# A change to a kernel

A Trainium2 kernel in raw Bass. Each change is traced through the code before it is run; then its result is given, and at the end why.

## The inputs

From the reference program:

~~~python
kernel_name = 'mk_sandwich_d1_jaxref_r4_7fc7d1'
_drawn_inputs = setup_inputs
def setup_inputs(seed: int=0):
    np.random.seed(seed)
    _w = jnp.asarray
    def _L0_attn_setup():
        import jax, jax.numpy as jnp
        import numpy as np
        B, S, D = (2, 512, 256)
        H = 16
        HD = D // H
        SCALE = HD ** (-0.5)
        key = jax.random.key(seed)
        ks = jax.random.split(key, 9)
        init = lambda k, shape: jax.random.normal(k, shape, dtype=jnp.float32) * (1.0 / np.sqrt(shape[-1]))
        return {'x': jax.random.normal(ks[0], (B, S, D), dtype=jnp.float32), 'wq': init(ks[1], (D, D)), 'bq': jnp.zeros((D,), jnp.float32), 'wk': init(ks[2], (D, D)), 'bk': jnp.zeros((D,), jnp.float32), 'wv': init(ks[3], (D, D)), 'bv': jnp.zeros((D,), jnp.float32), 'wo': init(ks[4], (D, D)), 'bo': jnp.zeros((D,), jnp.float32)}
    _L0_attn_in = _L0_attn_setup()
    def _L0_ffn_setup():
        import jax, jax.numpy as jnp
        import numpy as np
        TOP_K = 2
        key = jax.random.key(seed)
        ks = jax.random.split(key, 6)
        B, S, D, E = (8, 1024, 256, 8)
        s = 1.0 / np.sqrt(D)
        return {'x': jax.random.normal(ks[0], (B, S, D), dtype=jnp.float32), 'Wr': jax.random.normal(ks[1], (D, E), dtype=jnp.float32) * s, 'br': jnp.zeros((E,), dtype=jnp.float32), 'W1': jax.random.normal(ks[2], (E, D, D), dtype=jnp.float32) * s, 'b1': jnp.zeros((E, D), dtype=jnp.float32), 'W2': jax.random.normal(ks[3], (E, D, D), dtype=jnp.float32) * s, 'b2': jnp.zeros((E, D), dtype=jnp.float32)}
    _L0_ffn_in = _L0_ffn_setup()
    _d = {'L0_attn_x': _L0_attn_in['x'], 'L0_attn_wq': _L0_attn_in['wq'], 'L0_attn_bq': _L0_attn_in['bq'], 'L0_attn_wk': _L0_attn_in['wk'], 'L0_attn_bk': _L0_attn_in['bk'], 'L0_attn_wv': _L0_attn_in['wv'], 'L0_attn_bv': _L0_attn_in['bv'], 'L0_attn_wo': _L0_attn_in['wo'], 'L0_attn_bo': _L0_attn_in['bo'], 'L0_ffn_Wr': _L0_ffn_in['Wr'], 'L0_ffn_br': _L0_ffn_in['br'], 'L0_ffn_W1': _L0_ffn_in['W1'], 'L0_ffn_b1': _L0_ffn_in['b1'], 'L0_ffn_W2': _L0_ffn_in['W2'], 'L0_ffn_b2': _L0_ffn_in['b2']}
    _x0 = _d['L0_attn_x']
    _d['L0_attn_x'] = jax.random.normal(jax.random.fold_in(jax.random.key(seed), 1), (4, 2048, 256), dtype=_x0.dtype)
    del _x0
    return _d
def setup_inputs(seed=0):
    import zlib
    import numpy as np
    out = dict(_drawn_inputs(seed))
    spreads = {'L0_attn_bq': (0.0, 0.1),
     'L0_attn_bk': (0.0, 0.1),
     'L0_attn_bv': (0.0, 0.1),
     'L0_attn_bo': (0.0, 0.1),
     'L0_ffn_br': (0.0, 0.1),
     'L0_ffn_b1': (0.0, 0.1),
     'L0_ffn_b2': (0.0, 0.1)}
    factors = {}
    for name, (base, spread) in spreads.items():
        noise = np.random.default_rng([zlib.crc32(name.encode()), seed]).standard_normal(out[name].shape)
        drawn = base * np.exp(spread * noise) if base else spread * noise
        out[name] = jnp.asarray(drawn.astype(out[name].dtype))
    for name, factor in factors.items():
        out[name] = (out[name] * factor).astype(out[name].dtype)
    return out
~~~

## The kernel

This version passes the check below. Parts that the changes do not touch are left out, as marked.

~~~python
from contextlib import ExitStack
import concourse.bass as bass
from concourse import mybir
F32 = mybir.dt.float32
BF16 = mybir.dt.bfloat16
I32 = mybir.dt.int32
ALU = mybir.AluOpType
ACT = mybir.ActivationFunctionType
AX = mybir.AxisListType
P = 128
B, S, D = 4, 2048, 256
H, HD = 16, 16
E = 8
KD = D // P
CH = 512
TT = CH // P
NC = S // CH
NT = S // P
HG = 4
NG = H // HG
VW = 32
EPS = 1e-5
SCALE = float(HD) ** -0.5
NEG = -1e30
SLOTS = [(0, 0), (0, 1), (1, 0), (0, 2), (1, 1), (2, 0)]
KR = HD * len(SLOTS)
class Chain:
    def __init__(self, eng, sem, base):
        self.eng, self.sem, self.base, self.n = eng, sem, base, 0
    def mark(self, ins):
        self.n += 1
        ins.then_inc(self.sem, 1)
    def wait(self):
        self.eng.wait_ge(self.sem, self.base + self.n)
LN_MARKS = 4
class LayerNorm:
    def __init__(self, nc, sb, name):
        self.nc = nc
        self.stats = sb(name + "_stats", [P, TT, 6], F32)
        self.tmp = sb(name + "_tmp", [P, 4, TT], F32)
        self.mean = sb(name + "_mean", [P, TT], F32)
        self.var = sb(name + "_var", [P, TT], F32)
        self.std = sb(name + "_std", [P, TT], F32)
        self.rstd = sb(name + "_rstd", [P, TT], F32)
    def variance(self, chain, src, var_done):
# ... lines 46 to 54 left out
        v.scalar_tensor_tensor(out=tmp[:, 3, :], in0=tmp[:, 0, :], scalar=float(D // 4), in1=tmp[:, 0, :],
                               op0=ALU.mult, op1=ALU.mult)
        chain.mark(v.tensor_scalar(self.mean[:, :], tmp[:, 2, :], 0.5, None, ALU.mult))
        chain.wait()
        v.tensor_tensor(self.var[:, :], tmp[:, 3, :], tmp[:, 1, :], ALU.add).then_inc(var_done, 1)
    def root(self, eps, std_done):
        self.nc.scalar.activation(self.std[:, :], self.var[:, :], ACT.Sqrt, bias=eps[:, 0:1],
                                  scale=1.0 / D).then_inc(std_done, 1)
    def normalise(self, chain, src, dst):
        v = self.nc.vector
        chain.mark(v.reciprocal(self.rstd[:, :], self.std[:, :]))
        chain.wait()
        for t in range(TT):
            last = v.tensor_scalar(dst[:, t], src[:, t], self.mean[:, t:t + 1], self.rstd[:, t:t + 1],
                                   ALU.subtract, ALU.mult)
        return last
class Constants:
    IDENT, EPS_SET, BUILT = 2, 3, 6 + E
    LOADS = 4
    def __init__(self, nc, ctx):
        def sb(name, shape, dt):
            return ctx.enter_context(nc.sbuf_tensor(name, shape, dt))
# ... lines 77 to 86 left out
        self.set = ctx.enter_context(nc.semaphore("const_set"))
        self.loaded = ctx.enter_context(nc.semaphore("const_loaded"))
    def build_first(self, pool):
        self.nc.gpsimd.memset(self.ident[:, :], 0.0).then_inc(self.set, 1)
        pool.wait_ge(self.set, 1)
        self.nc.gpsimd.affine_select(out=self.ident[:, :], in_=self.ident[:, :], compare_op=ALU.not_equal,
                                     fill=1.0, base=0, pattern=[[-1, P]], channel_multiplier=1
                                     ).then_inc(self.set, 1)
        self.nc.gpsimd.memset(self.eps[:, :], EPS).then_inc(self.set, 1)
    def build_rest(self, pool):
        self.nc.gpsimd.memset(self.above[:, :], 0.0).then_inc(self.set, 1)
        pool.wait_ge(self.set, 4)
        self.nc.gpsimd.tensor_copy(self.identb[:, :], self.ident[:, :]).then_inc(self.set, 1)
        self.nc.gpsimd.affine_select(out=self.above[:, :], in_=self.above[:, :], compare_op=ALU.is_ge, fill=NEG,
                                     base=0, pattern=[[-1, P]], channel_multiplier=1).then_inc(self.set, 1)
        for e in range(E):
            pool.wait_ge(self.set, 6 + e)
            self.nc.gpsimd.memset(self.place[:, e:e + 1], float(e - E)).then_inc(self.set, 1)
    def load(self, sp, ins):
        sp.dma_start(self.wo[:, :], ins["wo"].rearrange("(k p) n -> p k n", p=P)).then_inc(self.loaded, 16)
        sp.dma_start(self.wr[:, :], ins["wr"].rearrange("(k p) n -> p k n", p=P)).then_inc(self.loaded, 16)
        sp.dma_start(self.bo[:, :], ins["bo"].partition_broadcast(P)).then_inc(self.loaded, 16)
        sp.dma_start(self.br[:, :], ins["br"].unsqueeze(0)).then_inc(self.loaded, 16)
class Groups:
    LOADS = 2 * len(SLOTS) + 2
    def __init__(self, nc, ctx, qk_scr, v_scr):
        self.nc, self.qk_scr, self.v_scr = nc, qk_scr, v_scr
        self.qT = ctx.enter_context(nc.sbuf_tensor("g_qT", [P, 2, HG, S], BF16))
        self.kT = ctx.enter_context(nc.sbuf_tensor("g_kT", [P, 2, HG, S], BF16))
        self.vS = ctx.enter_context(nc.sbuf_tensor("g_v", [P, 2, NT, HG * VW], F32))
        self.loaded = [ctx.enter_context(nc.semaphore(f"g_loaded{p}")) for p in range(2)]
    def write_ones(self, done):
        self.nc.gpsimd.memset(self.kT[KR:KR + 1, :, :, :], 1.0).then_inc(done, 1)
    def load(self, sp, at, g):
        for t, buf in enumerate((self.qT, self.kT)):
            for s, slot in enumerate(SLOTS):
                sp.dma_start(buf[s * HD:(s + 1) * HD, g],
                             self.qk_scr[t, slot[t], bass.ds(at * HG * HD, HG * HD), :]
                             .rearrange("(h d) n -> d h n", d=HD)).then_inc(self.loaded[g], 16)
        for t in range(0, NT, NT // 2):
            sp.dma_start(self.vS[:, g, t:t + NT // 2], self.v_scr[bass.ds(at, 1), t * P:(t + NT // 2) * P]
                         .rearrange("a (t p) n -> p (a t) n", p=P)).then_inc(self.loaded[g], 16)
def stage_a(nc, ins, qk_scr, v_scr, consts, groups, shared):
    with ExitStack() as ctx:
        def sb(name, shape, dt):
            return ctx.enter_context(nc.sbuf_tensor(name, shape, dt))
        def pb(name, shape, dt):
            return ctx.enter_context(nc.psum_tensor(name, shape, dt))
        def sem(name):
            return ctx.enter_context(nc.semaphore(name))
# ... lines 137 to 169 left out
        STORES = 2 * KD + NG
        x_t = ins["x"].rearrange("b (c t p) d -> (b c) p t d", p=P, t=TT)
        block = ctx.enter_context(nc.Block())
        def batches(eng, body):
            with eng.Fori(0, B - 1) as b:
                body(b, False)
            body(B - 1, True)
        @block.sync
        def _(sp):
            sp.dma_start(x_sb[:, 0], x_t[0]).then_inc(x_ld[0], 16)
            for i, name in enumerate(("wq", "wk", "wv")):
                sp.dma_start(w[:, i], ins[name].rearrange("(k p) n -> p k n", p=P)).then_inc(w_ld, 16)
            with nc.allow_non_contiguous_dma(reason="512 words of bias"):
                for i, name in enumerate(("bq", "bk")):
                    sp.dma_start(bqk[:, i], ins[name].rearrange("(k p) -> p k", p=P)).then_inc(w_ld, 16)
            sp.dma_start(bvb[:, :], ins["bv"].partition_broadcast(P)).then_inc(w_ld, 16)
            sp.dma_start(x_sb[:, 1], x_t[1]).then_inc(x_ld[1], 16)
            def body(b, last):
                for c in range(NC):
                    n = b * NC + c
                    p = c % 2
                    if not (last and c >= NC - 3):
                        sp.wait_ge(xn_done, n + 2)
                        load_x(n + 3, 1 - p)
                    sp.wait_ge(chunk_done, n + 1 + 1)
                    for t in range(2):
                        for m in range(KD):
                            sp.dma_start(qk_scr[t, :, bass.ds(b * D + m * P, P), c * CH:(c + 1) * CH]
                                         .rearrange("s p n -> p s n"),
                                         parts[:, p, t * KD + m]).then_inc(stored[p], 16)
                    for g in range(NG):
                        sp.dma_start(v_scr[bass.ds(b * NG + g, 1), c * CH:(c + 1) * CH, :]
                                     .rearrange("a (t p) n -> p (a t) n", p=P),
                                     v_sb[:, p, :, g * HG * VW:(g + 1) * HG * VW]).then_inc(stored[p], 16)
                    if last and c == 0:
                        for q in range(2):
                            sp.wait_ge(stored[q], 16 + 16 * STORES * NC // 2)
                        groups.load(sp, 0, 0)
            def load_x(n, p):
                sp.dma_start(x_sb[:, p], x_t[bass.ds(n, 1)].rearrange("a p t d -> p (a t) d")).then_inc(x_ld[p], 16)
            sp.wait_ge(xn_done, 1)
            load_x(2, 0)
            batches(sp, body)
            for p in range(2):
                sp.wait_ge(stored[p], 16 + 16 * STORES * B * NC // 2)
            consts.load(sp, ins)
        @block.gpsimd
        def _(pool):
            consts.build_first(pool)
            nc.gpsimd.memset(v_sb[:, :, :, :], 0.0).then_inc(v_set, 1)
            pool.wait_ge(v_set, 1)
            nc.gpsimd.memset(v_sb[:, :, :, :].rearrange("p b t (h e) -> p (b t h) e", e=VW)[:, :, HD:HD + 1],
                             1.0).then_inc(v_set, 1)
            pool.wait_ge(v_set, 2)
            groups.write_ones(v_set)
            pool.wait_ge(v_set, 3)
            consts.build_rest(pool)
        @block.vector
        def _(v):
            def variance(b, c):
                chain = Chain(v, chain_s, (b * NC + c) * LN_MARKS)
                v.wait_ge(x_ld[c % 2], (b * 2 + c // 2 + 1) * 16)
                ln.variance(chain, x_sb[:, c % 2], var_done)
                return chain
            def normalise(chain, b, c):
                v.wait_ge(std_done, b * NC + c + 1)
                ln.normalise(chain, x_sb[:, c % 2], xn[:, c % 2]).then_inc(xn_done, 1)
            def body(b, last):
                for c in range(NC):
                    n = b * NC + c
                    p = c % 2
                    after = (b, c + 2) if c + 2 < NC else None if last else (b + 1, c + 2 - NC)
                    if after:
                        chain = variance(*after)
                    v.wait_ge(chunk_done, n + 1)
                    v.wait_ge(hi_done, n + 1)
                    nc.vector.tensor_tensor(rest[:, :, :], full[:, :, :], parts[:, p, :, 0],
                                            ALU.subtract).then_inc(rest_done, 1)
                    if after:
                        normalise(chain, *after)
                    v.wait_ge(mid_done, n + 1)
                    nc.vector.tensor_tensor(parts[:, p, :, 2], rest[:, :, :], parts[:, p, :, 1], ALU.subtract)
                    v.wait_ge(v_done, n + 1)
                    for t in range(0, TT, 2):
                        ins_ = nc.vector.tensor_tensor(
                            v_sb[:, p, t:t + 2].rearrange("p t (h e) -> p t h e", e=VW)[:, :, :, 0:HD],
                            psV[:, t:t + 2].rearrange("p t (h e) -> p t h e", e=HD),
                            bvb[:, :].rearrange("p (h e) -> p h e", e=HD).unsqueeze(1).to_broadcast([P, 2, H, HD]),
                            ALU.add)
                    ins_.then_inc(chunk_done, 1)
# ... lines 260 to 262 left out
            v.wait_ge(w_ld, 6 * 16)
            nc.vector.tensor_scalar(bqs[:, :], bqk[:, 0], SCALE, None, ALU.mult).then_inc(b_scaled, 1)
            batches(v, body)
        @block.scalar
        def _(act):
            def root(b, c):
                act.wait_ge(var_done, b * NC + c + 1)
                ln.root(consts.eps, std_done)
            def copy_xT(b, c):
                act.wait_ge(turned, b * NC + c + 1)
                nc.scalar.copy(xT[:, c % 2], psT[:, :, :]).then_inc(xT_done, 1)
            def body(b, last):
                for c in range(NC):
                    n = b * NC + c
                    p = c % 2
                    after = None if last and c == NC - 1 else (b, c + 1) if c + 1 < NC else (b + 1, 0)
                    for i in range(2 * KD):
                        act.wait_ge(qk_done, n * 2 * KD + i + 1)
                        t, m = divmod(i, KD)
                        nc.scalar.activation(full[:, i], psQK[:, i], ACT.Identity,
                                             bias=bqs[:, m:m + 1] if t == 0 else bqk[:, 1, m:m + 1],
                                             scale=SCALE if t == 0 else 1.0).then_inc(full_s, 1)
                    if after:
                        copy_xT(*after)
                    act.wait_ge(stored[p], 16 + (b * 2 + c // 2) * 16 * STORES)
                    act.wait_ge(full_s, (n + 1) * 2 * KD)
                    nc.scalar.copy(parts[:, p, :, 0], full[:, :, :]).then_inc(hi_done, 1)
                    if c + 2 < NC:
                        root(b, c + 2)
                    elif not last:
                        root(b + 1, c + 2 - NC)
                    act.wait_ge(rest_done, n + 1)
                    nc.scalar.copy(parts[:, p, :, 1], rest[:, :, :]).then_inc(mid_done, 1)
            act.wait_ge(consts.set, consts.EPS_SET)
            for p in range(2):
                act.sem_inc(stored[p], 16)
            root(0, 0)
            root(0, 1)
            copy_xT(0, 0)
            act.wait_ge(b_scaled, 1)
            batches(act, body)
        @block.tensor
        def _(pe):
            def turn(b, c):
                pe.wait_ge(xn_done, b * NC + c + 1)
                for k in range(KD):
                    for t in range(TT):
                        ins_ = nc.tensor.transpose(psT[:, k, t * P:(t + 1) * P], xn[:, c % 2, t, k * P:(k + 1) * P],
                                                   ident[:, :])
                ins_.then_inc(turned, 1)
            def body(b, last):
                for c in range(NC):
                    n = b * NC + c
                    p = c % 2
                    pe.wait_ge(xT_done, n + 1)
                    for i in range(2 * KD):
                        t, m = divmod(i, KD)
                        for k in range(KD):
                            ins_ = nc.tensor.matmul(psQK[:, i], w[:, t, k, m * P:(m + 1) * P], xT[:, p, k],
                                                    start=(k == 0), stop=(k == KD - 1))
                        ins_.then_inc(qk_done, 1)
                    if c + 1 < NC:
                        turn(b, c + 1)
                    elif not last:
                        turn(b + 1, 0)
                    pe.wait_ge(chunk_done, n + 1)
                    for t in range(TT):
                        for k in range(KD):
                            ins_ = nc.tensor.matmul(psV[:, t], xT[:, p, k, t * P:(t + 1) * P], w[:, 2, k],
                                                    start=(k == 0), stop=(k == KD - 1))
                    ins_.then_inc(v_done, 1)
            pe.wait_ge(consts.set, consts.IDENT)
            pe.wait_ge(w_ld, 6 * 16)
            pe.sem_inc(chunk_done, 1)
            turn(0, 0)
            batches(pe, body)
GK = sum(TT * (c + 1) for c in range(NC))
BK = 2 * GK
KEY_STEPS = [(g, c, kt) for g in range(2) for c in range(NC) for kt in range(TT * (c + 1))]
PV_LAG = 2
BANKS = 3
PBUF = 4
NPAIR = B * NG // 2
CHUNKS = 2 * NC
SLOTS_OF_STEP = 3
def max_jobs():
    jobs = []
    for g in range(2):
        for c in range(NC):
            for qt in range(TT):
                for pc in range(c + 1):
                    together = 1 if pc < c else min(HG, TT // (qt + 1))
                    if (g, c, qt) == (1, 0, 0):
                        together = 2
                    for h in range(0, HG, together):
                        jobs.append(["max", 0, g, c, qt, pc, range(h, h + together), False])
            jobs[-1][-1] = True
    ends = [i for i, job in enumerate(jobs) if job[-1]]
    out = []
    for i in range(len(jobs)):
        out.append(tuple(jobs[i]))
        if i - 2 in ends:
            out.append(("turn_max", 0, *jobs[i - 2][2:4]))
        if i == 1:
            out.append(("turn_max", -1, 1, NC - 1))
    return out
MAX_JOBS = max_jobs()
def width(c, qt, pc):
    return min(CH, (TT * c + qt + 1) * P - pc * CH)
def dve_cost(job):
    return 200 if job[0] == "turn_max" else 70 + len(job[6]) * width(*job[3:6])
def pe_cost(job):
    return P * 4 if job[0] == "turn_max" else len(job[6]) * (width(*job[3:6]) + P * (job[5] == job[3]))
def step_cost(j):
    cols = [0, 0]
    for i, s in enumerate((j, j - PV_LAG)):
        if 0 <= s < BK:
            _, c, kt = KEY_STEPS[s]
            cols[i] = CH - max(0, kt - TT * c) * P
    return [2 * cols[0], 2 * cols[0], 4 * cols[1]]
def out_jobs(j):
    s = j - PV_LAG - 2
    if j == BK + 2:
        s = BK - 1
    if 0 <= s < BK and (s + 1 == BK or KEY_STEPS[s + 1][:2] != KEY_STEPS[s][:2]) and (s != BK - 1 or j == BK + 2):
        return [("turn_out", *KEY_STEPS[s][:2])]
    return []
def pair_jobs(done, until, quick=False):
    jobs = [MAX_JOBS[i % len(MAX_JOBS)] for i in range(done, until)]
    jobs = [(x[0], x[1] + i // len(MAX_JOBS), *x[2:]) for i, x in enumerate(jobs, done)]
    if until == len(MAX_JOBS):
        jobs.append(("turn_max", 0, 1, NC - 1))
    rate = (sum(map(dve_cost, MAX_JOBS))
            / (sum(sum(step_cost(j)) for j in range(BK)) + sum(map(pe_cost, MAX_JOBS))))
    now = spent = 0.0
    steps = []
    for j in range(BK + 3):
        slots = [out_jobs(j), [], []]
        for s, cost in enumerate(step_cost(j)):
            now += cost
            while jobs and (spent < rate * now or (j == BK + 1 and s == 2)
                            or quick and needed(jobs, j)):
                job = jobs.pop(0)
                spent += dve_cost(job)
                now += pe_cost(job)
                slots[s].append(job)
        steps.append(slots)
    return steps
def needed(jobs, j):
    return any(x[0] == "turn_max" and x[1] * BK + KEY_STEPS.index((x[2], x[3], 0)) <= j + MARGIN for x in jobs)
MARGIN = 3
def in_time(steps):
    return all(job[1] * BK + KEY_STEPS.index((job[2], job[3], 0)) >= j + MARGIN
               for j, slots in enumerate(steps) for slot in slots for job in slot if job[0] == "turn_max")
LEAD = next(n for n in range(len(MAX_JOBS)) if in_time(pair_jobs(n, n + len(MAX_JOBS))))
LEAD_JOBS = [x for x in MAX_JOBS[:LEAD] if x[1] == 0]
BODY_JOBS = pair_jobs(LEAD, LEAD + len(MAX_JOBS))
LAST_JOBS = pair_jobs(LEAD, len(MAX_JOBS))
N_LEAD = len(LEAD_JOBS)
N_BODY = sum(len(slot) for slots in BODY_JOBS for slot in slots)
assert N_BODY % BANKS == 0 and BK % PBUF == 0
def stage_b(nc, consts, groups, ctx_all):
    with ExitStack() as ctx:
        def sb(name, shape, dt):
            return ctx.enter_context(nc.sbuf_tensor(name, shape, dt))
        def pb(name, shape, dt):
            return ctx.enter_context(nc.psum_tensor(name, shape, dt))
        def sem(name):
            return ctx.enter_context(nc.semaphore(name))
        ident, identb, above = consts.ident, consts.identb, consts.above
        qT, kT, vS, loaded = groups.qT, groups.kT, groups.vS, groups.loaded
        prob = sb("b_prob", [P, PBUF, HG, CH], F32)
        pmax = sb("b_pmax", [P, 2, HG * TT, NC], F32)
        nmax = sb("b_nmax", [P, 2, HG * TT], F32)
        nmT = sb("b_nmT", [HG * TT, 2, P], BF16)
        outT = sb("b_outT", [P, 2, CH], F32)
        rsum = sb("b_rsum", [P, 2, TT, HG], F32)
        psS = pb("b_psS", [P, HG, CH], F32)
        ring = pb("b_ring", [P, BANKS, CH], F32)
        psO = pb("b_psO", [P, CH], F32)
        nm_ld = [[sem(f"b_nm{p}{c}") for c in range(NC)] for p in range(2)]
        ring_full = sem("b_ring_full")
        ring_free = sem("b_ring_free")
        nm_done = sem("b_nm_done")
        scored = sem("b_scored")
        exp_done = sem("b_exp_done")
        stood = sem("b_stood")
        masked = sem("b_masked")
        pv_done = sem("b_pv_done")
        out_copied = sem("b_out_copied")
        out_turned = sem("b_out_turned")
        LOADS = Groups.LOADS
        block = ctx.enter_context(nc.Block())
        def pairs(eng, body):
            with eng.Fori(0, NPAIR - 1) as it:
                body(it, BODY_JOBS, False)
            body(NPAIR - 1, LAST_JOBS, True)
        def chunk_index(it, g, c):
            return it * CHUNKS + g * NC + c
        @block.sync
        def _(sp):
            def place_max(q, g, c, r):
                sp.wait_ge(ring_free, r + 1)
                for h in range(HG):
                    sp.dma_start(qT[KR:KR + 1, g % 2, h, c * CH:(c + 1) * CH].rearrange("o (q n) -> o q n", n=P),
                                 nmT[h * TT:(h + 1) * TT, c % 2, :]).then_inc(nm_ld[g % 2][c], 16)
            def body(it, steps, last):
                i = N_LEAD
                for j, slots in enumerate(steps):
                    for job in sum(slots, []):
                        if job[0] == "turn_max":
                            place_max(*job[1:], it * N_BODY + i)
                        i += 1
                    if j == GK + PV_LAG + 1 and not last:
                        sp.wait_ge(pv_done, it * BK + GK + PBUF)
                        groups.load(sp, it * 2 + 2, 0)
                if not last:
                    sp.wait_ge(pv_done, it * BK + BK + PBUF)
                    groups.load(sp, it * 2 + 3, 1)
            groups.load(sp, 1, 1)
            for r, job in enumerate(LEAD_JOBS):
                if job[0] == "turn_max":
                    place_max(*job[1:], r)
            pairs(sp, body)
        @block.gpsimd
        def _(pool):
            def body(it, steps, last):
                for j, (g, c, kt) in enumerate(KEY_STEPS):
                    i = kt - TT * c
                    if i >= 0:
                        pool.wait_ge(exp_done, it * 2 * BK + 2 * (j + 1) + 2)
                        pool.sem_inc(stood, 1)
                        tile = prob[:, j % PBUF, :, i * P:(i + 1) * P]
                        nc.gpsimd.affine_select(out=tile, in_=tile, compare_op=ALU.is_ge, fill=0.0, base=0,
                                                pattern=[[0, HG], [1, P]], channel_multiplier=-1
                                                ).then_inc(masked, 1)
            pairs(pool, body)
        def ends_chunk(s):
            return s + 1 == BK or KEY_STEPS[s + 1][:2] != KEY_STEPS[s][:2]
        @block.vector
        def _(v):
            def do(job, r, bank, it):
                if job[0] == "max":
                    _, q, g, c, qt, pc, heads, ends = job
                    k = len(heads)
                    w = width(c, qt, pc)
                    v.wait_ge(ring_full, r + 1)
                    nc.vector.tensor_reduce(
                        pmax[:, c % 2].rearrange("p (h t) n -> p h t n", t=TT)[:, heads[0]:heads[0] + k, qt, pc],
                        ring[:, bank, 0:k * w].rearrange("p (k w) -> p k w", k=k), AX.X, ALU.max).then_inc(ring_free, 1)
                    if ends:
                        v.wait_ge(ring_free, r + 1)
                        nc.vector.tensor_reduce(nmax[:, c % 2], pmax[:, c % 2, :, 0:c + 1], AX.X, ALU.max,
                                                negate=True).then_inc(nm_done, 1)
                elif job[0] == "turn_max":
                    _, q, g, c = job
                    v.wait_ge(ring_full, r + 1)
                    bg, bc = (g, c - 2) if c >= 2 else (1 - g, c + 2)
                    count = (it + q + (0 if c < 2 and g == 0 else 1)) * 16 * HG
                    if not (isinstance(count, int) and count == 0):
                        v.wait_ge(nm_ld[bg][bc], count)
                    nc.vector.tensor_copy(nmT[:, c % 2], ring[0:HG * TT, bank, 0:P]).then_inc(ring_free, 1)
                else:
                    _, g, c = job
                    v.wait_ge(ring_full, r + 1)
                    o = ring[:, bank, :].rearrange("p (t h e) -> p t h e", t=TT, h=HG)
                    nc.vector.reciprocal(rsum[:, c % 2], o[:, :, :, HD]).then_inc(out_turned, 1)
                    v.wait_ge(out_turned, chunk_index(it, g, c) + 1 + 2)
                    nc.vector.tensor_tensor(
                        ctx_all[:, bass.ds(it * NT + c * TT, TT), g * HG * HD:(g + 1) * HG * HD]
                        .rearrange("p t (h e) -> p t h e", e=HD),
                        o[:, :, :, 0:HD], rsum[:, c % 2].unsqueeze(3).to_broadcast([P, TT, HG, HD]),
                        ALU.mult).then_inc(ring_free, 1)
            def body(it, steps, last):
                i = N_LEAD
                for slots in steps:
                    for job in sum(slots, []):
                        do(job, it * N_BODY + i, i % BANKS, it)
                        i += 1
            v.sem_inc(out_turned, 2)
            for r, job in enumerate(LEAD_JOBS):
                do(job, r, r % BANKS, 0)
            pairs(v, body)
        @block.scalar
        def _(act):
            def body(it, steps, last):
                for j in range(BK + PV_LAG):
                    if j < BK:
                        g, c, kt = KEY_STEPS[j]
                        off = max(0, kt - TT * c) * P
                        act.wait_ge(pv_done, it * BK + j + 1 - PBUF + PBUF)
                        for s in range(2):
                            act.wait_ge(scored, it * 2 * BK + 2 * j + s + 1)
                            nc.scalar.activation(prob[:, j % PBUF, 2 * s:2 * s + 2, off:CH],
                                                 psS[:, 2 * s:2 * s + 2, off:CH], ACT.Exp).then_inc(exp_done, 1)
                    s = j - PV_LAG
                    if s >= 0 and ends_chunk(s):
                        g, c, _ = KEY_STEPS[s]
                        x = chunk_index(it, g, c)
                        act.wait_ge(pv_done, it * BK + s + 1 + PBUF)
                        act.wait_ge(out_turned, x - 1 + 2)
                        nc.scalar.copy(outT[:, c % 2], psO[:, :]).then_inc(out_copied, 1)
            act.sem_inc(exp_done, 2)
            act.sem_inc(out_copied, 1)
            pairs(act, body)
        @block.tensor
        def _(pe):
            def do(job, r, bank, it):
                if not (isinstance(r, int) and r < BANKS):
                    pe.wait_ge(ring_free, r + 1 - BANKS)
                if job[0] == "max":
                    _, q, g, c, qt, pc, heads, ends = job
                    t = TT * c + qt
                    w = width(c, qt, pc)
                    if c == qt == pc == heads[0] == 0:
                        pe.wait_ge(loaded[g], (it + q + 1) * 16 * LOADS)
                    for i, h in enumerate(heads):
                        ins_ = nc.tensor.matmul(ring[:, bank, i * w:(i + 1) * w], qT[0:KR, g, h, t * P:(t + 1) * P],
                                                kT[0:KR, g, h, pc * CH:pc * CH + w], start=True, stop=pc < c)
                        if pc == c:
                            ins_ = nc.tensor.matmul(ring[:, bank, (i + 1) * w - P:(i + 1) * w], identb[:, :],
                                                    above[:, :], start=False, stop=True)
                    ins_.then_inc(ring_full, 1)
                elif job[0] == "turn_max":
                    _, q, g, c = job
                    pe.wait_ge(nm_done, chunk_index(it + q, g, c) + 1)
                    nc.tensor.transpose(ring[0:HG * TT, bank, 0:P], nmax[:, c % 2], ident[:, :]
                                        ).then_inc(ring_full, 1)
                else:
                    _, g, c = job
                    pe.wait_ge(out_copied, chunk_index(it, g, c) + 1 + 1)
                    for t in range(TT):
                        ins_ = nc.tensor.transpose(ring[:, bank, t * P:(t + 1) * P],
                                                   outT[:, c % 2, t * P:(t + 1) * P], ident[:, :])
                    ins_.then_inc(ring_full, 1)
            def body(it, steps, last):
                i = N_LEAD
                for j, slots in enumerate(steps):
                    for s in range(SLOTS_OF_STEP):
                        if s < 2 and j < BK:
                            g, c, kt = KEY_STEPS[j]
                            off = max(0, kt - TT * c) * P
                            if kt == 0 and s == 0:
                                pe.wait_ge(nm_ld[g][c], (it + 1) * 16 * HG)
                            pe.wait_ge(exp_done, it * 2 * BK + 2 * j + s - 1 + 2)
                            for h in (2 * s, 2 * s + 1):
                                ins_ = nc.tensor.matmul(psS[:, h, off:CH], kT[0:KR + 1, g, h, kt * P:(kt + 1) * P],
                                                        qT[0:KR + 1, g, h, c * CH + off:(c + 1) * CH],
                                                        start=True, stop=True)
                            ins_.then_inc(scored, 1)
                        jj = j - PV_LAG
                        if s == 2 and 0 <= jj < BK:
                            g, c, kt = KEY_STEPS[jj]
                            off = max(0, kt - TT * c) * P
                            if kt >= TT * c:
                                diag = sum(1 for (_, c2, k2) in KEY_STEPS[:jj + 1] if k2 >= TT * c2)
                                pe.wait_ge(masked, it * (2 * NT) + diag)
                            else:
                                pe.wait_ge(exp_done, it * 2 * BK + 2 * (jj + 1) + 2)
                            if kt == 0:
                                pe.wait_ge(out_copied, chunk_index(it, g, c) + 1)
                            for h in range(HG):
                                ins_ = nc.tensor.matmul(psO[h * VW:(h + 1) * VW, off:CH],
                                                        vS[:, g, kt, h * VW:(h + 1) * VW],
                                                        prob[:, jj % PBUF, h, off:CH],
                                                        start=(kt == 0), stop=(kt == TT * (c + 1) - 1))
                            ins_.then_inc(pv_done, 1)
                        for job in slots[s]:
                            do(job, it * N_BODY + i, i % BANKS, it)
                            i += 1
            pe.wait_ge(consts.set, consts.BUILT)
            pe.sem_inc(pv_done, PBUF)
            for r, job in enumerate(LEAD_JOBS):
                do(job, r, r % BANKS, 0)
            pairs(pe, body)
def wait_for(eng, sem, count):
    if not (isinstance(count, int) and count <= 0):
        eng.wait_ge(sem, count)
def stage_c(nc, ins, consts, ctx_all, out):
    with ExitStack() as ctx:
        def sb(name, shape, dt):
            return ctx.enter_context(nc.sbuf_tensor(name, shape, dt))
        def pb(name, shape, dt):
            return ctx.enter_context(nc.psum_tensor(name, shape, dt))
        def sem(name):
            return ctx.enter_context(nc.semaphore(name))
        ident, wo, wr, place = consts.ident, consts.wo, consts.wr, consts.place
        x_sb = sb("c_x", [P, 2, TT, D], F32)
        cc = sb("c_cc", [P, 2, KD, TT, P], F32)
        ccT = sb("c_ccT", [P, KD, CH], F32)
        attn = sb("c_attn", [P, TT, D], F32)
        x1 = sb("c_x1", [P, NC, TT, D], F32)
        y = sb("c_y", [P, TT, D], F32)
        yT = sb("c_yT", [P, KD, NC, CH], F32)
        w1e = sb("c_w1e", [P, 2, KD, D], F32)
        w2e = sb("c_w2e", [P, 2, KD, D], F32)
        b1e = sb("c_b1e", [P, 2, KD], F32)
        b2e = sb("c_b2e", [P, 2, D], F32)
        b2half = sb("c_b2half", [P, D], F32)
        b2mean = sb("c_b2mean", [P, D], F32)
        hT = sb("c_hT", [P, 2, KD, CH], F32)
        ffn = sb("c_ffn", [P, TT, D], F32)
        out_sb = sb("c_out", [P, 2, TT, D], F32)
        rt = sb("c_rt", [1, 6, E], F32)
        best = sb("c_best", [1, 4], F32)
        chosen = sb("c_chosen", [1, 2], I32)
        ln_a = LayerNorm(nc, sb, "c_ln_a")
        ln_x = LayerNorm(nc, sb, "c_ln_x")
        ln_f = LayerNorm(nc, sb, "c_ln_f")
        psT = pb("c_psT", [P, KD, CH], F32)
        psA = pb("c_psA", [P, TT, D], F32)
        psH = pb("c_psH", [P, 2, CH], F32)
        psO = pb("c_psO", [P, TT, D], F32)
        x_ld = [sem(f"c_x_ld{p}") for p in range(2)]
        cc_ld = [sem(f"c_cc_ld{p}") for p in range(2)]
        ctx_turned = sem("c_ctx_turned")
        ccT_done = sem("c_ccT_done")
        a_done = sem("c_a_done")
        a_read = sem("c_a_read")
        chain_a, chain_x, chain_f = sem("c_chain_a"), sem("c_chain_x"), sem("c_chain_f")
        var_a, var_x, var_f = sem("c_var_a"), sem("c_var_x"), sem("c_var_f")
        std_a, std_x, std_f = sem("c_std_a"), sem("c_std_x"), sem("c_std_f")
        norm_a = sem("c_norm_a")
        x1_done = sem("c_x1_done")
        y_done = sem("c_y_done")
        y_turned = sem("c_y_turned")
        yT_done = sem("c_yT_done")
        logits = sem("c_logits")
        chain_r = sem("c_chain_r")
        idx_done = sem("c_idx_done")
        stood = sem("c_stood")
        w1_ld = sem("c_w1_ld")
        w2_ld = sem("c_w2_ld")
        h_done = sem("c_h_done")
        gelu_done = sem("c_gelu_done")
        o_done = sem("c_o_done")
        o_read = sem("c_o_read")
        chain_b = sem("c_chain_b")
        norm_f = sem("c_norm_f")
        out_done = sem("c_out_done")
        stored = [sem(f"c_stored{p}") for p in range(2)]
        W_LOADS = 4
        x_t = ins["x"].rearrange("b (c t p) d -> (b c) p t d", p=P, t=TT)
        out_t = out.rearrange("b (c t p) d -> (b c) p t d", p=P, t=TT)
        block = ctx.enter_context(nc.Block())
        def ahead(b, c, k):
            b, c = b + (c + k) // NC, (c + k) % NC
            n = b * NC + c
            return None if isinstance(n, int) and not 0 <= n < B * NC else (b, c, n)
        def steps(eng, step):
            for c in range(NC):
                step(-1, c)
            with eng.Fori(0, B - 1) as b:
                for c in range(NC):
                    step(b, c)
            for c in range(NC):
                step(B - 1, c)
        @block.sync
        def _(sp):
            def load_x(n, p):
                sp.dma_start(x_sb[:, p], x_t[bass.ds(n, 1)].rearrange("a p t d -> p (a t) d")).then_inc(x_ld[p], 16)
            def chosen_experts():
                return [sp.value_load(chosen[0:1, i:i + 1], min_val=0, max_val=E - 1) for i in range(2)]
            def load_w1(b):
                sp.wait_ge(idx_done, b + 1)
                sp.sem_inc(stood, 1)
                e = chosen_experts()
                if not (isinstance(b, int) and b == 0):
                    sp.wait_ge(gelu_done, b * NC * 2 * KD + 2)
                for i in range(2):
                    sp.dma_start(w1e[:, i], ins["w1"][bass.ds(e[i], 1)].rearrange("a (k p) n -> p (a k) n", p=P)
                                 ).then_inc(w1_ld, 16)
                    with nc.allow_non_contiguous_dma(reason="256 words of bias"):
                        sp.dma_start(b1e[:, i], ins["b1"][bass.ds(e[i], 1)].rearrange("a (k p) -> p (a k)", p=P)
                                     ).then_inc(w1_ld, 16)
            def load_w2(b):
                sp.wait_ge(o_read, b * NC + 1)
                sp.sem_inc(stood, 1)
                e = chosen_experts()
                for i in range(2):
                    sp.dma_start(w2e[:, i], ins["w2"][bass.ds(e[i], 1)].rearrange("a (k p) n -> p (a k) n", p=P)
                                 ).then_inc(w2_ld, 16)
                    sp.dma_start(b2e[:, i], ins["b2"][bass.ds(e[i], 1)].rearrange("a d -> (a d)")
                                 .partition_broadcast(P)).then_inc(w2_ld, 16)
            def step(b, c):
                new = ahead(b, c, 4)
                if new and not (isinstance(b, int) and new[2] < 2):
                    sp.wait_ge(x1_done, new[2] - 1)
                    load_x(new[2], new[1] % 2)
                if c == NC - 1 and not (isinstance(b, int) and b == B - 1):
                    load_w1(b + 1)
                if ahead(b, c, 0):
# ... lines 755 to 760 left out
            for n in range(2):
                load_x(n, n)
            steps(sp, step)
            for p in range(2):
                sp.wait_ge(stored[p], 16 + 16 * B * NC // 2)
        @block.gpsimd
        def _(pool):
            def load_ctx(b, c):
                for k in range(KD):
                    pool.dma_start(cc[:, c % 2, k], ctx_all[:, bass.ds((b * KD + k) * NT + c * TT, TT), :]
                                 ).then_inc(cc_ld[c % 2], 16)
            def step(b, c):
                new = ahead(b, c, 4)
                if new and not (isinstance(b, int) and new[2] < 2):
                    pool.wait_ge(ctx_turned, new[2] - 1)
                    pool.sem_inc(stood, 1)
                    load_ctx(*new[:2])
            for n in range(2):
                load_ctx(0, n)
            steps(pool, step)
        @block.vector
        def _(v):
            def take_projection(b, c, n):
                v.wait_ge(a_done, n + 1)
                nc.vector.tensor_tensor(attn[:, :, :], psA[:, :, :],
                                        consts.bo[:, :].unsqueeze(1).to_broadcast([P, TT, D]), ALU.add
                                        ).then_inc(a_read, 1)
                v.wait_ge(a_read, n + 1)
                ln_a.variance(Chain(v, chain_a, n * LN_MARKS), attn, var_a)
            def add_attention(b, c, n):
                v.wait_ge(std_a, n + 1)
                ln_a.normalise(Chain(v, chain_a, n * LN_MARKS + LN_MARKS - 1), attn, attn).then_inc(norm_a, 1)
                v.wait_ge(norm_a, n + 1)
                v.wait_ge(x_ld[c % 2], (b * 2 + c // 2 + 1) * 16)
                nc.vector.tensor_tensor(x1[:, c], x_sb[:, c % 2], attn[:, :, :], ALU.add).then_inc(x1_done, 1)
                v.wait_ge(x1_done, n + 1)
                ln_x.variance(Chain(v, chain_x, n * LN_MARKS), x1[:, c], var_x)
            def normalise_x1(b, c, n):
                v.wait_ge(std_x, n + 1)
                wait_for(v, y_turned, n)
                ln_x.normalise(Chain(v, chain_x, n * LN_MARKS + LN_MARKS - 1), x1[:, c], y).then_inc(y_done, 1)
            def route(b):
# ... lines 803 to 820 left out
                nc.vector.tensor_scalar(chosen[:, :], best[:, :].rearrange("o (i two) -> o i two", two=2)[:, :, 1],
                                        float(E), None, ALU.add).then_inc(idx_done, 1)
            def experts_end(b, c, n):
                p = c % 2
                if c == 0:
                    v.wait_ge(w2_ld, (b + 1) * 16 * W_LOADS)
                    nc.vector.tensor_scalar(b2half[:, :], b2e[:, 0], 0.5, None, ALU.mult).then_inc(chain_b, 1)
                    v.wait_ge(chain_b, b * 2 + 1)
                    nc.vector.scalar_tensor_tensor(out=b2mean[:, :], in0=b2e[:, 1], scalar=0.5, in1=b2half[:, :],
# ... lines 830 to 845 left out
            def step(b, c):
                for k, part in ((2, normalise_x1), (3, add_attention), (4, take_projection), (0, experts_end)):
                    which = ahead(b, c, k)
                    if which:
                        part(*which)
                turned = ahead(b, c, 2)
                if turned and turned[1] == 0:
                    route(turned[0])
            v.wait_ge(consts.set, consts.BUILT)
            v.wait_ge(consts.loaded, 16 * consts.LOADS)
            v.sem_inc(o_read, 1)
            for p in range(2):
                v.sem_inc(stored[p], 16)
            steps(v, step)
        @block.scalar
        def _(act):
            def copy_ctx(b, c, n):
                act.wait_ge(ctx_turned, n + 1)
                nc.scalar.copy(ccT[:, :, :], psT[:, :, :]).then_inc(ccT_done, 1)
            def gelu(b, c, n):
                if c == 0:
                    act.wait_ge(w1_ld, (b + 1) * 16 * W_LOADS)
                for i in range(2 * KD):
                    e, m = divmod(i, KD)
                    act.wait_ge(h_done, n * 2 * KD + i + 1)
                    nc.scalar.activation(hT[:, e, m], psH[:, i % 2], ACT.Gelu, bias=b1e[:, e, m:m + 1]
                                         ).then_inc(gelu_done, 1)
            def root_x1(b, c, n):
                act.wait_ge(var_x, n + 1)
                ln_x.root(consts.eps, std_x)
            def copy_y(b, c, n):
                act.wait_ge(y_turned, n + 1)
                nc.scalar.copy(yT[:, :, c], psT[:, :, :]).then_inc(yT_done, 1)
            def root_attn(b, c, n):
                act.wait_ge(var_a, n + 1)
                ln_a.root(consts.eps, std_a)
            def root_ffn(b, c, n):
                act.wait_ge(var_f, n + 1)
                ln_f.root(consts.eps, std_f)
            def step(b, c):
                for k, part in ((4, copy_ctx), (0, gelu), (3, root_x1), (2, copy_y), (4, root_attn), (0, root_ffn)):
                    which = ahead(b, c, k)
                    if which:
                        part(*which)
            act.sem_inc(gelu_done, 2)
            steps(act, step)
        @block.tensor
        def _(pe):
            def turn_ctx(b, c, n):
                wait_for(pe, yT_done, n - 2)
                pe.wait_ge(cc_ld[c % 2], (b * 2 + c // 2 + 1) * 16 * KD)
                for k in range(KD):
                    for t in range(TT):
                        ins_ = nc.tensor.transpose(psT[:, k, t * P:(t + 1) * P], cc[:, c % 2, k, t], ident[:, :])
                ins_.then_inc(ctx_turned, 1)
            def project(b, c, n):
                pe.wait_ge(ccT_done, n + 1)
                wait_for(pe, a_read, n)
                if c == 3:
                    pe.wait_ge(idx_done, b + 1)
                for t in range(TT):
                    for k in range(KD):
                        ins_ = nc.tensor.matmul(psA[:, t], ccT[:, k, t * P:(t + 1) * P], wo[:, k],
                                                start=(k == 0), stop=(k == KD - 1))
                ins_.then_inc(a_done, 1)
            def turn_y(b, c, n):
                pe.wait_ge(y_done, n + 1)
                for k in range(KD):
                    for t in range(TT):
                        ins_ = nc.tensor.transpose(psT[:, k, t * P:(t + 1) * P], y[:, t, k * P:(k + 1) * P],
                                                   ident[:, :])
                ins_.then_inc(y_turned, 1)
            def score_experts(b, n):
                pe.wait_ge(yT_done, n + 1)
                pe.wait_ge(a_read, n + 3)
                for k in range(KD):
                    ins_ = nc.tensor.matmul(psA[0:1, 0, 0:E], yT[:, k, 0, 0:1], wr[:, k],
                                            start=(k == 0), stop=(k == KD - 1))
                ins_.then_inc(logits, 1)
# ... lines 925 to 946 left out
            def step(b, c):
                for k, part in ((4, turn_ctx), (0, hidden), (4, project), (2, turn_y), (0, outer)):
                    which = ahead(b, c, k)
                    if which:
                        part(*which)
                turned = ahead(b, c, 2)
                if turned and turned[1] == 0:
                    score_experts(turned[0], turned[2])
            pe.wait_ge(consts.loaded, 16 * consts.LOADS)
            steps(pe, step)
def program(nc, ins, out):
    qk_scr = nc.dram_tensor("qk_parts", (2, 3, B * D, S), BF16, kind="Internal").ap()
    v_scr = nc.dram_tensor("v_ones", (B * NG, S, HG * VW), F32, kind="Internal").ap()
    with ExitStack() as outer:
        shared = outer.enter_context(nc.sbuf_tensor("shared", [P, B * KD * NT * P], F32))
        ctx_all = shared[:, :].rearrange("p (n d) -> p n d", d=P)
        consts = Constants(nc, outer)
        with ExitStack() as ctx:
            groups = Groups(nc, ctx, qk_scr, v_scr)
            stage_a(nc, ins, qk_scr, v_scr, consts, groups, shared)
            stage_b(nc, consts, groups, ctx_all)
        stage_c(nc, ins, consts, ctx_all, out)
_NAMES = {"x": "L0_attn_x", "wq": "L0_attn_wq", "bq": "L0_attn_bq", "wk": "L0_attn_wk", "bk": "L0_attn_bk",
          "wv": "L0_attn_wv", "bv": "L0_attn_bv", "wo": "L0_attn_wo", "bo": "L0_attn_bo", "wr": "L0_ffn_Wr",
          "br": "L0_ffn_br", "w1": "L0_ffn_W1", "b1": "L0_ffn_b1", "w2": "L0_ffn_W2", "b2": "L0_ffn_b2"}
def kernel(**inputs):
    import numpy as _np
    import concourse.bacc as _bacc
    from concourse import mybir as _mybir
    from concourse.bass_utils import run_bass_kernel_spmd as _run
    nc = _bacc.Bacc("TRN2", target_bir_lowering=False, num_devices=1)
    arrays, aps = {}, {}
    for short, name in _NAMES.items():
        a = _np.ascontiguousarray(inputs[name])
        arrays[f"in_{name}"] = a
        aps[short] = nc.dram_tensor(f"in_{name}", a.shape, _mybir.dt.from_np(a.dtype), kind="ExternalInput").ap()
    out = nc.dram_tensor("out_0", (B, S, D), F32, kind="ExternalOutput").ap()
    program(nc, aps, out)
    r = _run(nc, [arrays], core_ids=[0])
    return r.results[0]["out_0"]
~~~

## The check

Each version is built for the chip and then run in the instruction-level simulator with its race detector on. The run must end, and the outputs must be finite and agree with the reference within bounds. A version can fail by a data race, a semaphore race, a deadlock, NaN or inf, wrong values, a read of memory that it has not written, or a refusal by the build. The simulator fills memory that was never written with NaN and refuses most reads of bytes that still belong to an earlier tile.

## Change 1, to the kernel above

~~~diff
--- before.py
+++ after.py
@@ -387,7 +387,7 @@
     if 0 <= s < BK and (s + 1 == BK or KEY_STEPS[s + 1][:2] != KEY_STEPS[s][:2]) and (s != BK - 1 or j == BK + 2):
         return [("turn_out", *KEY_STEPS[s][:2])]
     return []
-def pair_jobs(done, until, quick=False):
+def pair_jobs(done, until, quick=1.0):
     jobs = [MAX_JOBS[i % len(MAX_JOBS)] for i in range(done, until)]
     jobs = [(x[0], x[1] + i // len(MAX_JOBS), *x[2:]) for i, x in enumerate(jobs, done)]
     if until == len(MAX_JOBS):
@@ -400,8 +400,8 @@
         slots = [out_jobs(j), [], []]
         for s, cost in enumerate(step_cost(j)):
             now += cost
-            while jobs and (spent < rate * now or (j == BK + 1 and s == 2)
-                            or quick and needed(jobs, j)):
+            while jobs and (spent < quick * rate * now or (j == BK + 1 and s == 2)
+                            or quick > 1 and needed(jobs, j)):
                 job = jobs.pop(0)
                 spent += dve_cost(job)
                 now += pe_cost(job)
@@ -409,16 +409,19 @@
         steps.append(slots)
     return steps
 def needed(jobs, j):
-    return any(x[0] == "turn_max" and x[1] * BK + KEY_STEPS.index((x[2], x[3], 0)) <= j + MARGIN for x in jobs)
+    return any(x[0] == "turn_max" and x[1] * BK + KEY_STEPS.index((x[2], x[3], 0)) <= j + MARGIN + 1 for x in jobs)
+QUICK = 1.6
 MARGIN = 3
 def in_time(steps):
     return all(job[1] * BK + KEY_STEPS.index((job[2], job[3], 0)) >= j + MARGIN
                for j, slots in enumerate(steps) for slot in slots for job in slot if job[0] == "turn_max")
 LEAD = next(n for n in range(len(MAX_JOBS)) if in_time(pair_jobs(n, n + len(MAX_JOBS))))
-LEAD_JOBS = [x for x in MAX_JOBS[:LEAD] if x[1] == 0]
+N_LEAD = sum(x[1] == 0 for x in MAX_JOBS[:LEAD])
+FIRST = MAX_JOBS.index(("turn_max", 0, 0, 0)) + 4
+FIRST_JOBS = pair_jobs(FIRST, LEAD + len(MAX_JOBS), QUICK)
+LEAD_JOBS = [x for x in MAX_JOBS[:FIRST] if x[1] == 0]
 BODY_JOBS = pair_jobs(LEAD, LEAD + len(MAX_JOBS))
 LAST_JOBS = pair_jobs(LEAD, len(MAX_JOBS))
-N_LEAD = len(LEAD_JOBS)
 N_BODY = sum(len(slot) for slots in BODY_JOBS for slot in slots)
 assert N_BODY % BANKS == 0 and BK % PBUF == 0
 def stage_b(nc, consts, groups, ctx_all):
@@ -454,7 +457,8 @@
         LOADS = Groups.LOADS
         block = ctx.enter_context(nc.Block())
         def pairs(eng, body):
-            with eng.Fori(0, NPAIR - 1) as it:
+            body(0, FIRST_JOBS, False)
+            with eng.Fori(1, NPAIR - 1) as it:
                 body(it, BODY_JOBS, False)
             body(NPAIR - 1, LAST_JOBS, True)
         def chunk_index(it, g, c):
@@ -467,7 +471,7 @@
                     sp.dma_start(qT[KR:KR + 1, g % 2, h, c * CH:(c + 1) * CH].rearrange("o (q n) -> o q n", n=P),
                                  nmT[h * TT:(h + 1) * TT, c % 2, :]).then_inc(nm_ld[g % 2][c], 16)
             def body(it, steps, last):
-                i = N_LEAD
+                i = len(LEAD_JOBS) if steps is FIRST_JOBS else N_LEAD
                 for j, slots in enumerate(steps):
                     for job in sum(slots, []):
                         if job[0] == "turn_max":
@@ -534,7 +538,7 @@
                         o[:, :, :, 0:HD], rsum[:, c % 2].unsqueeze(3).to_broadcast([P, TT, HG, HD]),
                         ALU.mult).then_inc(ring_free, 1)
             def body(it, steps, last):
-                i = N_LEAD
+                i = len(LEAD_JOBS) if steps is FIRST_JOBS else N_LEAD
                 for slots in steps:
                     for job in sum(slots, []):
                         do(job, it * N_BODY + i, i % BANKS, it)
@@ -596,7 +600,7 @@
                                                    outT[:, c % 2, t * P:(t + 1) * P], ident[:, :])
                     ins_.then_inc(ring_full, 1)
             def body(it, steps, last):
-                i = N_LEAD
+                i = len(LEAD_JOBS) if steps is FIRST_JOBS else N_LEAD
                 for j, slots in enumerate(steps):
                     for s in range(SLOTS_OF_STEP):
                         if s < 2 and j < BK:
~~~

### Trace

1. The diff, hunk by hunk.
 - `pair_jobs`: `quick` becomes a float that multiplies `rate * now`; `needed` is used only for `quick > 1`.
 - Constants: `needed` looks one step further; `QUICK = 1.6`; `N_LEAD` is redefined; new `FIRST`, `FIRST_JOBS`; `LEAD_JOBS` is cut at `FIRST`.
 - `pairs`: `body(0, FIRST_JOBS, False)` is peeled and `Fori` starts at 1. This touches every stage B engine and semaphore.
 - SP, vector and tensor bodies: `i` starts at `len(LEAD_JOBS)` for the first pair. This moves ring bank `i % BANKS` and the `ring_full`/`ring_free` counts.

2. Sizes. `GK` = 4+8+12+16 = 40 and `BK` = 80. The diagonal of one (g, c) gives 1+2+4+4 = 11 max jobs, and chunk c adds 16c others. Group 0 has 44+96 = 140 jobs. Group 1 has 141, because (1,0,0) is split in two. With 8 `turn_max` entries, `MAX_JOBS` has 289. Eight `turn_out` jobs make `N_BODY` = 297, divisible by 3.

3. Does the ring numbering still join? Entry 2 is `("turn_max", -1, 1, 3)`. Chunk (0,0) ends at job 10, so its turn follows job 12 and has index 14. Hence `FIRST` = 18 and `LEAD_JOBS` has 17 entries, the -1 entry being dropped. `LEAD` is at least 15: in a body, a turn of (0,0) with q=0 would need 0 >= j+3. So `N_LEAD` = `LEAD` - 1, as before. `FIRST_JOBS` holds `LEAD`+289-18 jobs and 8 `turn_out`. Counting starts at 17 and ends at `LEAD`+296, and trip 1 starts at 297+`LEAD`-1, the same number. Banks and ring counts join.

4. Do the integer values of the peeled pair misbehave? `chunk_index(0, g, c)` is an integer. The `turn_max` count is 0 only for g=0, c<2, q=0, where the code skips the wait. For (0,2) it is 64, met by `place_max` of (0,0). The scalar wait on `pv_done` is j+1, with `PBUF` = 4 added beforehand. `Fori(1, 7)` runs trips 1 to 6 and then `body(7)` follows, so there are eight pairs. Nothing is lost.

5. Is a running max late in the first pair? The turn of (0,0) is in the lead. At j=0 `needed` pulls jobs through the turn of (0,1), whose key step is 4 <= 0+3+1. The others are pulled at least four steps ahead. None is late.

6. Can a job now be too early? The max job with q=1, g=0, c=qt=pc=0, index 289, executes on PE
 `pe.wait_ge(loaded[g], (it + q + 1) * 16 * LOADS)`,
 which for it=0 is two full loads of `loaded[0]`. The first load is `groups.load(sp, 0, 0)` in stage A. The second is in SP's body:
 `if j == GK + PV_LAG + 1 and not last:` then `sp.wait_ge(pv_done, it * BK + GK + PBUF)` and `groups.load(sp, it * 2 + 2, 0)`.
 It needs `pv_done` >= 44, that is 40 PV steps on PE. PV step 39 sits in slot 2 of step j=41. The question is the step of `FIRST_JOBS` at which job 289 lands.

7. Costs for `rate`. The columns of one group are 512*24 + 4*1280 = 17408. Step costs over 80 steps are 8*34816 less the lagged tail 4*(256+128) = 276992. PE cost of the jobs: one group has 4*7168 + 6*8192 = 77824, two have 155648, and the turns add 4096, so 159744. DVE cost: 281*70 = 19670, widths 2*69632 = 139264, turns 1600, together 160534. `rate` = 160534/436736 = 0.3676, and 1.6 times that is 0.588.

8. Jobs before `FIRST`. They are 16 max jobs and two turns. DVE cost is 5890 + 2328 + 582 + 400 = 9200. PE cost is 7168 + 2048 + 1024 + 1024 = 11264. Jobs 18 to 288 therefore cost 151334 on DVE and 148480 on PE.

9. The loop admits job 289 once `spent` = 151334 is below 0.588 * `now`, so at `now` of about 257300. Since `now` also contains the PE cost of the admitted jobs, only about 257300 - 148480 = 108800 must come from steps.
 Through step 23 (chunks 0 to 2) 8 times the columns is 79872. Every step of chunk 3 before its diagonal adds 4096, and the two-step lag takes off 4096. Then 79872 + 4096k - 4096 >= 108800 gives k just above 8, so job 289 lands at about step 32, slot granularity aside. `needed` can only pull jobs earlier. Nothing in `while jobs and (...)` holds back q=1 jobs, and `in_time` is not applied to `FIRST_JOBS` and bounds only lateness.

10. Is job 289 in the list? `until` is `LEAD` + 289 with `LEAD` >= 15, so it is, with q raised to 1.

11. Does the margin cover the estimate? The blocking region ends at step 41, slot 2. Between steps 32 and 41 lie about nine steps, or more than 25000 cost units, far above one job. With the factor 1.0, the same count to job 289 lies well beyond step 43: even starting from `FIRST`, `now` must reach 151334/0.3676 = 411700, so steps must supply 263000 of 276992. A larger `LEAD` lowers this, but the pace of the unchanged bodies is the old one.

12. Follow the machine. At about step 32 PE has issued PV steps up to about 29 or 30, so `pv_done` ends near 35. PE stands at `loaded[0]` >= 2*16*`LOADS`, and its queue carries the later PV matmuls behind that wait. SP reaches its load only after the `place_max` jobs of steps through 43, some of which need ring results PE has not made, and even past those it waits for `pv_done` >= 44. No other line increments `loaded[0]` for pair 1. PE waits on SP and SP on PE, on every schedule.

13. Is anything met before that? SP's load of group 1 is issued at the stage start and completes on its own. Ring reuse is guarded by `ring_free` with r+1-`BANKS`. `nmT` reuse is guarded by `nm_ld`, and `pmax` and `nmax` keep the same job order. The `place_max` writes for the first pair go to parts of row `KR` whose score matmuls wait on `nm_ld`. No race or unwritten read appears earlier. The left-out lines lie in other stages and helper bodies and do not bear on this cycle.

14. Weighing: the numbering joins and the first pair's maxima are timely. The 1.6 pace puts next-pair work into PE's stream about nine steps before the load it depends on can be released. That fault is certain, and the forecast is that the run stops in a deadlock in stage B's first pair.

Verdict before the run: it deadlocks (chance of passing: 4 in 100).

### Result

The version deadlocked.

~~~text
DeadlockException: Deadlock detected!
simulate(): machine quiescent with 32 timeline(s) still parked — deadlock:
  core 0 I-1233: parked on SemWait { wait: SyncWait { sync_type: semaphore, id: 133, ant_name: Some("b_ring_free"), wait_mode: sem_ge_imm, wait_value: Some(294), wait_reg: None }, receive_overhead_ns: 0 }
  core 0 I-1525: parked on SemWait { wait: SyncWait { sync_type: semaphore, id: 136, ant_name: Some("b_exp_done"), wait_mode: sem_ge_imm, wait_value: Some(76), wait_reg: None }, receive_overhead_ns: 8 }
  core 0 I-2464: parked on SemWait { wait: SyncWait { sync_type: semaphore, id: 132, ant_name: Some("b_ring_full"), wait_mode: sem_ge_imm, wait_value: Some(292), wait_reg: None }, receive_overhead_ns: 7 }
  core 0 I-4614: parked on SemWait { wait: SyncWait { sync_type: semaphore, id: 135, ant_name: Some("b_scored"), wait_mode: sem_ge_imm, wait_value: Some(66), wait_reg: None }, receive_overhead_ns: 8 }
  core 0 I-7352: parked on SemWait { wait: SyncWait { sync_type: semaphore, id: 102, ant_name: Some("g_loaded0"), wait_mode: sem_ge_imm, wait_value: Some(448), wait_reg: None }, receive_overhead_ns: 29 }
[cut]
~~~

## Trying a fix

Steps 6, 9 and 12 found it. I-7352 is PE at `g_loaded0` >= 448, two loads of 14 DMAs, in step 32. SP waits for `b_ring_free` 294, the (1,3) turn two jobs later, before its load. Next-pair jobs must follow step `GK + PV_LAG + 1`.

~~~diff
--- before.py
+++ after.py
@@ -401,6 +401,7 @@
         for s, cost in enumerate(step_cost(j)):
             now += cost
-            while jobs and (spent < quick * rate * now or (j == BK + 1 and s == 2)
-                            or quick > 1 and needed(jobs, j)):
+            while jobs and (quick == 1 or jobs[0][1] < 1 or j > GK + PV_LAG + 1) and (
+                    spent < quick * rate * now or (j == BK + 1 and s == 2)
+                    or quick > 1 and needed(jobs, j)):
                 job = jobs.pop(0)
                 spent += dve_cost(job)
~~~

In the first pair, q=1 jobs start at step 44, so PV step 39 and every `place_max` before SP's load precede them. The held (1,3) turn is first needed at key step 64. Job order and ring count stay the same, and the unchanged pace leaves `LEAD` and the loop body alone. The risk is a second fault in the burst at step 44 or in later pairs; the traced waits show none. Chance of passing: 92 in 100.

The patched version passed the check.

The run confirms the cure; the patched version was not run on a chip. Waits and load stay, and the first pair keeps its short lead and 1.6 pace for its own jobs. It gives up q=1 jobs before step 44 and holds the (1,3) turn queued behind them. "must follow step" is too strong: entries 289 and 290 could stand in step 43, with that turn after it. Moving SP's load earlier in its body would not cure it alone: the load would still wait for `pv_done` >= 44, and PE would still stop in step 32, with PV step 39 behind that stop.

## Why change 1 failed

Deciding rule, from the code: in the tensor stream no next-pair job may precede the work that its load waits for, nor a ring result that sync consumes before issuing that load. Before change 1, pair 0 ran `BODY_JOBS` at the plain rate, which kept this order. A chip would hang too: the Trainium skill's page "Debugging Trainium Hangs" lists unsatisfiable semaphore waits as a cause (not run).

The trace in hindsight. Steps 6 to 9 and 12 decided it. The recounts of 289 jobs, `rate` 0.3676, 151334, 148480 and step 32 hold.

Step 11 is false in "The blocking region ends at step 41, slot 2". Sync's load comes after the `place_max` jobs of steps through 43, so a turn queued behind job 289 can block it in steps 42 and 43 as well. Step 12 had allowed for such a turn. The conclusion is unaffected.

The result settles the "slot granularity" left open in step 9: the tensor engine stops in slot 0 of step 32. No deciding step rested on left-out lines.

To carry over. When a static job schedule is made to run ahead, check an upper bound on earliness as well as lateness: find the first job that waits on a reload, and compare its step with the last step whose results that reload waits for, directly or through the loader's earlier work.
